# A change to a kernel

A Trainium2 kernel in raw Bass. Each change is traced through the code before it is run; then its result is given, and at the end why.

## The inputs

The reference program's inputs, by name, type and shape:

~~~text
L0_attn_x: float32 [2, 1024, 256]
L0_attn_norm_w: float32 [256]
L0_attn_norm_b: float32 [256]
L0_attn_x_proj_w: float32 [256, 256]
L0_attn_dt_proj_w: float32 [256, 128]
L0_attn_dt_proj_b: float32 [256]
L0_attn_A_log: float32 [256, 64]
L0_attn_D_param: float32 [256]
L0_attn_out_proj_w: float32 [256, 256]
L0_ffn_gate_w: float32 [64, 256]
L0_ffn_gate_bias: float32 [64]
L0_ffn_w_up_shared: float32 [256, 512]
L0_ffn_w_down_shared: float32 [512, 256]
L0_ffn_w1_experts: float32 [64, 256, 128]
L0_ffn_w2_experts: float32 [64, 128, 256]
~~~

## The kernel

This version passes the check below. Parts that the changes do not touch are left out, as marked.

~~~python
import numpy as np
import concourse.bass as bass
from concourse import mybir
from contextlib import ExitStack
P = 128
T = 2048
NBATCH = 2
L = T // NBATCH
D = 256
N = 64
RANK = 128
PERIOD = 64
EXPERTS, TOPK, GROUPS, TOPG = 64, 6, 8, 4
INTER, SHARED = 128, 512
SCALE = 2.5
EPS = 1e-5
BIG = 1e30
TT = T // P
BLK = 8
CH = D // BLK
PAIRS = CH // 2
SL = NBATCH * PAIRS
GRP = 8
PRE = 1
NPRE = PRE * SL
LATE = (BLK - 1) * SL + 3
COMB = 2
GATHER0 = 216
EARLY = LATE - 4 - GATHER0
ROW_AT = [225 + 2 * n for n in range(16)]
MBUF = 3
NPAIR = 80
SLOTS = SL // 2 * (BLK - 1 - PRE)
REST = 14
FIRST = 4
AHEAD, PER_SCAN = 32, 2
NMT = 2 * NPAIR
NXT = NMT
DLEAD, GLEAD, ULEAD = 2, 4, 3
SUB = 4
NPK = 4
NGS = 4
GSLEAD = 8
YPART = {1: (0, 6), 3: (6, 11), 5: (11, 16)}
YSPREAD = {0: (0, 2), 1: (2, 5), 2: (5, 7), 3: (7, 9), 4: (9, 12), 5: (12, 14), 6: (14, 16)}
assert LATE <= (BLK - 1) * SL + GSLEAD - 1 and NMT >= (T * TOPK + EXPERTS * (P - 1)) // P
PARTS = 3
ROWS = PARTS * 2 * SUB
RING = 18
AGAIN, AGAIN_STEP = 6 * SL + 16, 1
def state_space_and_experts(nc, x, xprojT, dtT, vecs, A_l, outT, gateT, gbias, w_up, w_down, w_exp, out):
    f32, bf16 = mybir.dt.float32, mybir.dt.bfloat16
    i32, u32 = mybir.dt.int32, mybir.dt.uint32
    ALU, ACT, AX = mybir.AluOpType, mybir.ActivationFunctionType, mybir.AxisListType
    ctx = ExitStack()
    with ctx:
        def sb(name, shape, dt=f32):
            return ctx.enter_context(nc.sbuf_tensor(name, shape, dt))
        def sem(name):
            return ctx.enter_context(nc.semaphore(name))
        pk_d = nc.dram_tensor("pk_d", (NBATCH * D // (2 * SUB), P, 512), bf16, kind="Internal").ap()
        xg_d = nc.dram_tensor("xg_d", (NXT * P, D), f32, kind="Internal").ap()
        xs_d = nc.dram_tensor("xs_d", (T, D), f32, kind="Internal").ap()
        yg_d = nc.dram_tensor("yg_d", (NMT * P, D), f32, kind="Internal").ap()
        g_d = nc.dram_tensor("g_d", (D, NBATCH, L), f32, kind="Internal").ap()
        ys_d = nc.dram_tensor("ys_d", (D, NBATCH, L), f32, kind="Internal").ap()
        map_d = nc.dram_tensor("map_d", (2 * P, 1), u32, kind="Internal").ap()
        X = sb("X", [P, TT, D])
        XN = sb("XN", [P, TT, D])
        xnT = sb("xnT", [P, 2, T])
        vec = sb("vec", [P, 2, 4])
        wn = sb("wn", [P, TT, TOPK])
        slot = sb("slot", [P, TOPK, TT], i32)
        emap = sb("emap", [1, 2 * P], u32)
        ident = sb("ident", [P, P])
# ... lines 76 to 78 left out
        CB = sb("CB", [P, NBATCH, PERIOD, 32])
        H = sb("H", [P, 2 * GRP, L])
        U = sb("U", [P, 4, L])
        GS = sb("GS", [P, 2, L])
        PK = sb("PK", [P, NPK, 512], bf16)
        sel = sb("sel", [P, SUB, P], bf16)
        YS = sb("YS", [P, 2, P])
        XG = sb("XG", [P, MBUF, 2, D])
        WE = sb("WE", [P, MBUF, 2, 2 * INTER + D])
        W1 = WE[:, :, :, 0:2 * INTER].rearrange("p a u (k i) -> p a u k i", k=2)
        W2 = WE[:, :, :, 2 * INTER:]
        XT = sb("XT", [P, 2, 2, P])
        RL = sb("RL", [P, 2, P])
        AS = sb("AS", [P, 2, P])
        YO = sb("YO", [P, MBUF, 2, D])
        ps = ctx.enter_context(nc.psum_tensor("ps", [P, 8, 512], f32))
# ... lines 95 to 123 left out
        OH = [H[:, 8 + k // 2, k % 2 * 512:(k % 2 + 1) * 512].bitcast(bf16) for k in range(TOPK)]
# ... lines 125 to 199 left out
        u_pool = sem("u_pool")
        scan_done = sem("scan_done")
        y_filled = sem("y_filled")
        y_evac = sem("y_evac")
# ... lines 204 to 216 left out
        fin_free = sem("fin_free")
        comb = sem("comb")
        scaled_ident = sem("scaled_ident")
        rows_summed = sem("rows_summed")
# ... lines 221 to 235 left out
        def row(n):
            n %= RING
            return WE[:, n // 4, n % 4 // 2, n % 2 * D:(n % 2 + 1) * D] if n < 12 else XG[:, (n - 12) // 2, n % 2, :]
        def at_least_0(value):
            return max(value, 0) if isinstance(value, int) else value
        def vector_tile(i):
            return i < NPRE or i >= LATE or i % 4 == 3
        def on_gpsimd(it, c):
            return not vector_tile(it * SL + c) if isinstance(it, int) else c % 4 != 3
        def by_gpsimd(it, c):
            if isinstance(it, int):
                return sum(not vector_tile(i) for i in range(it * SL + c))
            return (it - PRE) * (SL // 4 * 3) + c // 4 * 3 + min(c % 4, 3)
        def by_vector(it, c):
            if isinstance(it, int):
                return sum(vector_tile(i) for i in range(it * SL + c))
            return NPRE + (it - PRE) * (SL // 4) + c // 4
        def by_dma(it, c):
            if isinstance(it, int):
                return sum(not vector_tile(i) and i % 2 == 0 for i in range(it * SL + c))
            return (it - PRE) * (SL // 2) + (c + 1) // 2
        def by_act(it, c):
            if isinstance(it, int):
                return sum(not vector_tile(i) and i % 4 == 1 for i in range(it * SL + c))
            return (it - PRE) * (SL // 4) + (c + 2) // 4
        def dma_slot(c):
            return c // 2 % NGS
        def act_slot(c):
            return c // 4 % 2
        def g_rows_dma(it, c):
            return on_gpsimd(it, c) and c % 2 == 0
        def g_copy_act(it, c):
            return on_gpsimd(it, c) and c % 4 == 1
        def two_g(it, c):
            return isinstance(it, int) and (it * SL + c < NPRE or it * SL + c >= LATE)
        def half_g(it, c):
            return not two_g(it, c) and not on_gpsimd(it, c)
        def a_tile(c):
            return ps[:, 2 * (c % 2):2 * (c % 2) + 2, :].rearrange("p a c -> p (a c)")
        def copy_step(i, k):
            return {(NPRE + 1, 0): 28, (NPRE + 1, 1): 29, (NPRE + 5, 0): 30}.get((i, k), i - 8 + 2 * k)
        def copies(it, s):
            n = it * SL + s if isinstance(it, int) else 3 * SL + s
            return [(k, i - n + s) for i in range(n, n + 10) for k in range(2)
                    if NPRE <= i < LATE and i % 4 == 1 and copy_step(i, k) == n]
        def spread_out(it):
            return it == 0 or it == BLK - 1
        def scatters_until(i):
            return min(AHEAD + PER_SCAN * min(i + 1, SL - GLEAD) + max(i + 1 - SL + GLEAD, 0), TT * TOPK)
        def row_steps(i):
            t = max((t for t in range(TT) if ROW_AT[t] <= i), default=None)
            return (t, i - ROW_AT[t]) if t is not None and i - ROW_AT[t] < 2 else None
        def beyond(it, c):
            return isinstance(it, int) and it * SL + c >= BLK * SL
        PAIR_SLOT = [n for n in range(FIRST, SLOTS - 2) if (n - FIRST) % REST != REST - 1][:NPAIR]
        assert len(PAIR_SLOT) == NPAIR
        def pair_in(n):
            return PAIR_SLOT.index(n) if n in PAIR_SLOT else None
        def pairs_until(n):
            return sum(a <= n for a in PAIR_SLOT)
        def again_piece(it, s):
            n = it * SL + s - AGAIN
            return n // AGAIN_STEP if 0 <= n < TT * AGAIN_STEP and n % AGAIN_STEP == 0 else None
        def rows_in(s):
            return [(row_steps(s)[0], TOPK // 2 * row_steps(s)[1] + k) for k in range(TOPK // 2)] if row_steps(s) else []
        def sums(t):
            return ps[:, 6, 0:D]
        def rows_summed_in(s):
            return row_steps(s - 2)[0] if row_steps(s - 2) and row_steps(s - 2)[1] == 0 else None
        block = ctx.enter_context(nc.Block())
        JOBS = ([(kind, 2 * g + h, who) for g in range(4) for kind, who in (("xn2T", "dve"), ("xnT", "act")) for h in range(2)]
                + [("dpre", q, "act") for q in range(3)] + [("dt", q, "dve") for q in range(2)]
                + [("dpre", 3, "act")] + [("dt", q, "dve") for q in range(2, 4)]
                + [("logit", q, "act") for q in range(2)] + [("B", q, "act") for q in range(4)]
                + [("C", q, "dve") for q in range(2)]
                + [("prefix", q, "act") for q in range(4)] + [("dt", q, "dve") for q in range(4, 8)])
        JN = {(k, q): n for n, (k, q, _) in enumerate(JOBS)}
        def bank_user(n):
            return n - 8 if n < 36 else n - 4
        def job_bank(n):
            return n % 8 if n < 36 else n - 36
        assert JN["prefix", 0] == 32 and JN["dt", 4] == 36 and [job_bank(JN["B", q]) for q in (2, 3)] == [4, 5]
        SH_FIRST, SH_LAST = 12, 24
        def shared_bank(step):
            return 4 + step % 2 if step < SH_LAST else 6
        def evac_no(n):
            return sum(1 for _, _, c in JOBS[:n + 1] if c == JOBS[n][2])
        @block.sync
        def _(sp):
            xv = x.rearrange("(k p) d -> p k d", p=P)
# ... lines 326 to 339 left out
            def store_zeros(first, last):
                for c in range(first, last):
                    sp.dma_start(zr[:, 8 * c:8 * c + 8, :], zeros).then_inc(zeros_stored, 16)
# ... lines 343 to 348 left out
            def load_rates(block_no, b):
                sp.dma_start(Acur[:, b, :], Aneg[:, bass.ds(block_no * PAIRS, PAIRS)]).then_inc(s_acur[b], 16)
            def load_sub(block_no, q):
                sub = q // (PAIRS // SUB) * (D // (2 * SUB)) + q % (PAIRS // SUB)
                sp.dma_start(PK[:, q % NPK, :],
                             pk_d[bass.ds(block_no * (PAIRS // SUB) + sub, 1)].rearrange("s (c r) t -> (s r) c t", r=16))\
                    .then_inc(s_pk[q % NPK], 16)
            def load_g(block_no, c):
                b, pair = c // PAIRS % NBATCH, c % PAIRS
                for d2 in (1, 0):
                    sp.dma_start(gslot[dma_slot(c)][d2 * N:(d2 + 1) * N, :],
                                 g_d[bass.ds(block_no * CH + 2 * pair + d2, 1), b, :].broadcast_to((N, L)))\
                        .then_inc(s_gs[dma_slot(c)], 16)
# ... lines 362 to 398 left out
            def load_inputs(p):
                sp.dma_start(XG[:, p % MBUF, :, :],
                             xg_d[p * 2 * P:(p + 1) * 2 * P, :].rearrange("(u p) d -> p u d", p=P))\
                    .then_inc(s_mx[p % MBUF], 16)
            def experts_of(p):
                return [sp.value_load(emap[0:1, bass.ds(p * 2 + u, 1)], min_val=0, max_val=EXPERTS - 1)
                        for u in range(2)]
            def load_weights(es, p):
                for u in range(2):
                    sp.dma_start(WE[:, p % MBUF, u, :],
                                 w_exp[bass.ds(es[u], 1)].rearrange("e p n -> (e p) n")).then_inc(s_we[p % MBUF], 16)
            def store_group(F, blk, s):
                par = s // GRP % 2
                sp.wait_ge(y_evac, F + 1)
                b, half = (s // PAIRS), (s // GRP) % 2
                for d2 in range(2):
                    dst = ys_d.rearrange("(k w g q) b (r c) -> k w b q r g c", k=BLK, w=2, q=2, r=PERIOD)
                    dst = dst[bass.ds(blk, 1), half, b, d2].rearrange("k r g c -> (k r) g c")
                    src = YS[d2:P - 1 + d2:2, par, :].rearrange("r (g c) -> r g c", g=GRP)
                    sp.dma_start(dst, src).then_inc(s_ys[par], 16)
            def body(it, moe):
                for s in range(SL):
                    if it == 0 and s == 20:
                        sp.wait_ge(sh_copied, TT)
                        sp.dma_start(xs_d.rearrange("(k p) d -> p k d", p=P), X[:, :, :]).then_inc(xs_stored, 16)
                    if again_piece(it, s) is not None:
                        k = again_piece(it, s)
                        sp.dma_start(XN[:, k, :], xs_d[k * P:(k + 1) * P, :]).then_inc(x_again, 16)
                    if it == PRE and s == 2 * FIRST - 4:
                        sp.wait_ge(scattered, 16 * TT * TOPK)
                        for p in range(MBUF):
                            load_inputs(p)
                            load_weights(experts_of(p), p)
                    if s % PAIRS == 0:
                        if not beyond(it, s + PAIRS):
                            sp.wait_ge(scan_done, it * SL + s)
                            load_rates(it + s // PAIRS, 1 - s // PAIRS)
                    if s % SUB == 0:
                        q = s // SUB + NPK - 1
                        if not beyond(it, q * SUB):
                            sp.wait_ge(dt_bcast, it * SL + (q - NPK + 1) * SUB + 1)
                            load_sub(it + q // (SL // SUB), q % (SL // SUB))
                    c = s + GSLEAD
                    if not beyond(it, c) and g_rows_dma(it, c):
                        n = by_gpsimd(it, c - 2 * NGS)
                        sp.wait_ge(xs_stored, 16)
                        if not isinstance(n, int) or it * SL + c - 2 * NGS >= NPRE:
                            sp.wait_ge(u_pool, n + 3)
                        load_g(it + c // SL, c % SL)
                    if s % GRP == GRP - 1:
                        F = it * 4 + s // GRP - 1
                        if not (isinstance(F, int) and F < 0):
                            ps_, pblk = ((s - GRP), it) if s >= GRP else (s - GRP + SL, it - 1)
                            store_group(F, pblk, ps_)
                    if it == BLK - 1 and s == 2 * GRP - 1:
                        sp.wait_ge(u_pool, by_gpsimd(BLK, 0) + 2)
                        for par in range(2):
                            sp.wait_ge(s_ys[par], 32 * ((BLK - 1) * 2))
                        sp.dma_start(yT[:, 0, :, :], ys_d[0:P, :, :]).then_inc(s_y[0], 16)
                        sp.dma_start(yT[0:P - CH, 1, :, :], ys_d[P:D - CH, :, :]).then_inc(s_y[1], 16)
                    if it == BLK - 1 and s == 26:
                        for par in range(2):
                            sp.wait_ge(s_ys[par], 32 * (BLK * 2 - 1))
                        sp.dma_start(yT[P - CH:, 1, 0, :], ys_d[D - CH:D, 0, :]).then_inc(s_y[2], 16)
                    if moe and s % 2 == 1:
                        n = (it - PRE) * (SL // 2) + s // 2
                        done, taken = pair_in(n - 2), pair_in(n)
                        if done is not None and done + MBUF < NPAIR:
                            es = experts_of(done + MBUF)
                            sp.wait_ge(moe_L2, done + 2)
                            load_weights(es, done + MBUF)
                        if taken is not None and taken + MBUF < NPAIR:
                            sp.wait_ge(moe_T, taken + 1)
                            load_inputs(taken + MBUF)
                        if done is not None:
                            sp.wait_ge(moe_out, done + 3)
                            sp.dma_start(yg_d[done * 2 * P:(done + 1) * 2 * P, :].rearrange("(u p) d -> p u d", p=P),
                                         YO[:, done % MBUF, :, :]).then_inc(s_mo[done % MBUF], 16)
# ... lines 477 to 491 left out
            for par in range(MBUF):
                sp.wait_ge(s_mo[par], 16 + 16 * len(range(par, NPAIR, MBUF)))
                sp.wait_ge(s_mx[par], 16 * len(range(par, NPAIR, MBUF)))
                sp.wait_ge(s_we[par], 32 * len(range(par, NPAIR, MBUF)))
        @block.gpsimd
        def _(pool):
            nc.gpsimd.memset(CB[:, :, :, :], 0.0).then_inc(zero_set, 1)
            nc.gpsimd.memset(ident[:, :], 0.0).then_inc(pchain, 1)
            nc.gpsimd.memset(sel[:, :, :], 0.0).then_inc(pchain, 1)
            pool.wait_ge(pchain, 1)
            nc.gpsimd.affine_select(out=ident[:, :], in_=ident[:, :], compare_op=ALU.not_equal, fill=1.0,
                                    base=0, pattern=[[-1, P]], channel_multiplier=1).then_inc(consts, 1)
# ... lines 504 to 513 left out
            nc.gpsimd.iota(pid, pattern=[[P, 2]], base=0, channel_multiplier=1,
                           allow_small_or_imprecise_dtypes=True).then_inc(consts, 1)
            pool.wait_ge(pchain, 4)
            tv = tri.rearrange("p (g h) -> p g h", g=GROUPS)
            nc.gpsimd.affine_select(out=tv, in_=tv, compare_op=ALU.is_gt, fill=0.0, base=0,
                                    pattern=[[1, GROUPS], [-1, GROUPS]], channel_multiplier=0)\
                .then_inc(consts, 1)
            nc.gpsimd.affine_select(out=ltri, in_=ltri, compare_op=ALU.is_gt, fill=0.0, base=0,
                                    pattern=[[1, P]], channel_multiplier=-1).then_inc(consts, 1)
            pool.wait_ge(consts, 6)
            for a in range(PARTS):
                for g in range(4):
                    pool.wait_ge(sel_ready, 4 * a + g)
                    v = sel[32 * g:32 * g + 32, :, :].rearrange("p j (h n) -> p j h n", h=2)
                    nc.gpsimd.affine_select(out=v, in_=v, compare_op=ALU.not_equal, fill=1.0, base=-2 * SUB * a,
                                            pattern=[[-2, SUB], [-1, 2], [0, N]], channel_multiplier=1)\
                        .then_inc(sel_ready, 1)
            pool.wait_ge(sel_ready, 4 * PARTS)
            def scatter(n):
                k, t = n // TT, n % TT
                pool.indirect_dma_start(xg_d, bass.IndirectOffsetOnAxis(ap=slot[:, k, t:t + 1].bitcast(u32), axis=0),
                                        XN[:, t, :], None).then_inc(scattered, 16)
            def body(it):
                for s in range(SL):
                    c = s + GLEAD
                    if not beyond(it, c) and on_gpsimd(it, c):
                        rows = gslot[dma_slot(c)] if g_rows_dma(it, c) else GS[:, act_slot(c), :]
                        if g_rows_dma(it, c):
                            pool.wait_ge(s_gs[dma_slot(c)], (by_dma(it, c) - dma_slot(c)) * 32 // NGS + 32)
                        else:
                            pool.wait_ge(g_copied, 2 * by_act(it, c) + 2)
                        pool.wait_ge(scan_done, it * SL + c - 3)
                        b = c // PAIRS % NBATCH
                        nc.gpsimd.tensor_tensor(U[:, c % 4, :], rows, B2[:, b * L:(b + 1) * L],
                                                ALU.mult).then_inc(u_pool, 1)
                    if it <= PRE:
                        i = it * SL + s
                        due = range(scatters_until(i - 1), scatters_until(i))
                        if len(due):
                            pool.wait_ge(scan_done, i + 1)
                        for n in due:
                            scatter(n)
                    n = it * SL + s - GATHER0
                    if n == 0:
                        for par in range(MBUF):
                            pool.wait_ge(s_mo[par], 16 + 16 * len(range(par, NPAIR, MBUF)))
                    if 0 <= n < EARLY:
                        gather(n)
            def gather(n):
                t, k = n // TOPK, n % TOPK
                if t >= 3:
                    pool.wait_ge(rows_summed, t - 2)
                pool.indirect_dma_start(row(n), None, yg_d,
                                        bass.IndirectOffsetOnAxis(ap=slot[:, k, t:t + 1].bitcast(u32), axis=0))\
                    .then_inc(s_g[n % RING], 16)
            def weight(k):
                pool.wait_ge(oh_ready, TOPK)
                if k >= 2:
                    pool.wait_ge(wn_summed, k - 1)
                nc.gpsimd.tensor_tensor(weighted[k % 2], OH[k], sc, ALU.mult).then_inc(oh_sc, 1)
            for k in range(TOPK):
                weight(k)
            pool.wait_ge(slots_ready, 1)
            pool.wait_ge(zeros_stored, 16 * (NXT // 8 + 4))
            for n in range(AHEAD):
                scatter(n)
            for it in range(PRE):
                body(it)
            for it in range(PRE, BLK - 1):
                body(it)
            body(BLK - 1)
            for n in range(EARLY, TT * TOPK):
                gather(n)
        @block.scalar
        def _(act):
            act.wait_ge(stats_ready, 1)
            nc.scalar.activation(rstd[:, :, :], rtmp[:, :, :], ACT.Sqrt).then_inc(sqrt_ready, 1)
            for t in range(TT):
                act.wait_ge(xn_ready, t + 1)
                nc.scalar.activation(XN2[:, t, :], XN[:, t, :], ACT.Copy, scale=rstd[:, 1, t:t + 1]).then_inc(xn2_ready, 1)
            for q in range(8):
                act.wait_ge(job_done, JN["xnT", q] + 1)
                h, g4 = q % 2, q // 2
                nc.scalar.copy(xnT[:, h, 512 * g4:512 * g4 + 512], ps[:, job_bank(JN["xnT", q]), :])\
                    .then_inc(act_evac, 1)
            for q in range(4):
                n = JN["dpre", q]
                act.wait_ge(job_done, n + 1)
                nc.scalar.copy(dpre[:, 512 * q:512 * q + 512], ps[:, job_bank(n), :]).then_inc(act_evac, 1)
            def log_of_one_plus(q):
                act.wait_ge(exp_ready, q + 1)
                if q >= 2:
                    act.wait_ge(g_stored, 16 * 2)
                nc.scalar.activation(l_t[q % 2], e_t[q], ACT.Ln, bias=1.0).then_inc(ln_ready, 1)
            def exp_of(q):
                act.wait_ge(z_ready, q + 1)
                nc.scalar.activation(e_t[q], e_t[q], ACT.Exp).then_inc(exp_ready, 1)
            def first_part(q, kind):
                act.wait_ge(g_done if kind else dt_done, q + 1)
                if q >= 2:
                    act.wait_ge(parts_stored, 16 * 12)
                nc.scalar.copy(prt3[q % 2][:, 2 * kind, :], upper(l_t[q % 2] if kind else z_t[q]))\
                    .then_inc(first_g if kind else first_t, 1)
            def second_part(q, kind):
                act.wait_ge(rest_g if kind else rest_t, q + 1)
                nc.scalar.copy(prt3[q % 2][:, 2 * kind + 1, :], upper(u_t[q % 2] if kind else e_t[q]))\
                    .then_inc(second_g if kind else second_t, 1)
# ... lines 621 to 628 left out
            for q in range(2):
                n = JN["logit", q]
                act.wait_ge(job_done, n + 1)
                nc.scalar.activation(U[:, 2, q * 512:(q + 1) * 512], ps[:, job_bank(n), :], ACT.Exp, scale=-1.0)\
                    .then_inc(act_evac, 1)
            second_part(0, 0)
# ... lines 635 to 639 left out
            for q in range(4):
                n = JN["B", q]
                act.wait_ge(job_done, n + 1)
                nc.scalar.copy(B2[:, 512 * q:512 * q + 512], ps[:, job_bank(n), :]).then_inc(act_evac, 1)
            act.wait_ge(wend_in, 16)
            for h in range(2):
                nc.scalar.activation(dwo[:, h, :], wo[:, h, :], ACT.Copy, scale=vec[:, h, 3:4]).then_inc(dwo_ready, 1)
            def shared_steps(first, last):
                for s in range(first, last):
                    q, i = s // 8, s % 8
                    bank = ps[:, shared_bank(s), :]
                    if i < 4:
                        n = 4 * q + i
                        act.wait_ge(up_mm, n + 1)
                        nc.scalar.activation(bank, bank, ACT.Relu).then_inc(up_relu, 1)
                        act.wait_ge(up_relu, n + 1)
                        nc.scalar.activation(hid[i], bank, ACT.Square).then_inc(up_sq, 1)
                    else:
                        t = 4 * q + i - 4
                        act.wait_ge(sh_mm, t + 1)
                        nc.scalar.copy(X[:, t, :], bank[:, 0:D]).then_inc(sh_copied, 1)
            shared_steps(0, SH_FIRST)
            for q in range(4):
                n = JN["prefix", q]
                act.wait_ge(job_done, n + 1)
                dst = pos if q < 2 else tot
                nc.scalar.copy(dst[:, 512 * (q % 2):512 * (q % 2) + 512], ps[:, job_bank(n), :]).then_inc(act_evac, 1)
            shared_steps(SH_FIRST, 20)
            exp_of(2)
# ... lines 669 to 682 left out
            second_part(3, 1)
            def decay(it, c):
                b, pair = c // PAIRS % NBATCH, c % PAIRS
                if pair == 0:
                    act.wait_ge(s_acur[b], (it + c // SL + 1) * 16)
                act.wait_ge(dt_bcast, it * SL + c + 1)
                nc.scalar.activation(a_tile(c), a_tile(c), ACT.Exp, scale=Acur[:, b, pair:pair + 1]).then_inc(a_ready, 1)
            def turn(h, b, first, last):
                yv = yT[:, h, b, :].rearrange("p (r c) -> p c r", r=PERIOD)[:, first:last, :]
                zv = xnT[:, h, b * L:(b + 1) * L].rearrange("p (c r) -> p c r", r=PERIOD)[:, first:last, :]
                nc.scalar.copy(zv, yv).then_inc(y_turned, 1)
            def scale_ident(m):
                t, k = m // TOPK, m % TOPK
                if m == 0:
                    act.wait_ge(consts, 1)
                    act.wait_ge(slots_ready, 1)
                if m == 8:
                    act.wait_ge(s_mo[0], 16 + 16 * len(range(0, NPAIR, MBUF)))
                if t >= 2:
                    act.wait_ge(rows_summed, t - 1)
                nc.scalar.activation(scaled[m % len(scaled)], ident[:, :], ACT.Copy, scale=wn[:, t, k:k + 1])\
                    .then_inc(scaled_ident, 1)
            def keep_sum(t):
                act.wait_ge(rows_summed, t + 1)
                nc.scalar.copy(XN[:, t, :], sums(t)).then_inc(comb, 1)
            def evac_group(F, par):
                if isinstance(F, int) and F < 0:
                    return
                act.wait_ge(y_filled, F + 1)
                act.wait_ge(s_ys[par], at_least_0((F - par) * 16))
                nc.scalar.copy(YS[:, par, :], ps[:, 7, 0:P]).then_inc(y_evac, 1)
            def body(it, moe):
                for s in range(SL):
                    if rows_summed_in(it * SL + s) is not None:
                        keep_sum(rows_summed_in(it * SL + s))
                    if not beyond(it, s + DLEAD):
                        decay(it, s + DLEAD)
                    if it == 0 and s % 2 == 1 and SH_LAST + s // 2 < 2 * TT:
                        shared_steps(SH_LAST + s // 2, SH_LAST + s // 2 + 1)
                    i = s // 2
                    n = (it - PRE) * (SL // 2) + i
                    done, middle, taken = ((pair_in(n - k) if moe and s % 2 == 0 else None) for k in (2, 1, 0))
                    if done is not None:
                        outputs(done)
                    if middle is not None:
                        m = middle + 1
                        act.wait_ge(moe_L1, m)
                        nc.scalar.activation(RL[:, :, :], ps[:, 4, 0:2 * P].rearrange("p (u t) -> p u t", u=2), ACT.Relu)\
                            .then_inc(moe_relu, 1)
                        act.wait_ge(moe_relu, m)
                        act.wait_ge(moe_L2, m)
                        nc.scalar.activation(AS[:, :, :], RL[:, :, :], ACT.Square).then_inc(moe_sq, 1)
                    if taken is not None:
                        act.wait_ge(moe_T, taken + 1)
                        nc.scalar.copy(XT[:, :, :, :].rearrange("p u k t -> p (u k t)"), ps[:, 6, :]).then_inc(moe_xT, 1)
                    for k, c in copies(it, s):
                        act.wait_ge(ga_bcast, 2 * by_act(it, c) + k + 1)
                        if k == 0 and not (isinstance(it, int) and it * SL + c - 8 < NPRE):
                            act.wait_ge(u_pool, by_gpsimd(it, c - 8) + 3)
                        nc.scalar.copy(GS[:, act_slot(c), 512 * k:512 * k + 512], ps[:, 5, :]).then_inc(g_copied, 1)
                    if it == BLK - 1 and s in (20, 21):
                        if s == 20:
                            act.wait_ge(s_y[0], 16)
                        turn(0, s - 20, 0, PERIOD // 4)
                    if it == BLK - 1 and s == SL - 1:
                        act.wait_ge(s_y[1], 16)
                        act.wait_ge(s_y[2], 16)
                        turn(1, 0, 0, PERIOD // 4)
                    for t, k in rows_in(it * SL + s + 1):
                        scale_ident(t * TOPK + k)
                    if s % GRP == (7 if spread_out(it) else 5):
                        evac_group(it * 4 + s // GRP - 1, (s // GRP - 1) % 2)
            def outputs(p):
                act.wait_ge(moe_L2, p + 2)
                act.wait_ge(s_mo[p % MBUF], p // MBUF * 16 + 16)
                nc.scalar.copy(YO[:, p % MBUF, :, :].rearrange("p u d -> p (u d)"), ps[:, 6, :]).then_inc(moe_out, 1)
            for c in range(DLEAD):
                decay(0, c)
            for it in range(PRE):
                body(it, False)
            for it in range(PRE, BLK - 1):
                body(it, True)
            body(BLK - 1, False)
            for i in range(BLK * SL, ROW_AT[-1] + 3):
                if rows_summed_in(i) is not None:
                    keep_sum(rows_summed_in(i))
                for t, k in rows_in(i + 1):
                    scale_ident(t * TOPK + k)
            evac_group(BLK * 4 - 1, 1)
            act.wait_ge(s_y[3], 32)
            for c in (0, 8):
                turn(1, 1, c, c + 8)
        @block.vector
        def _(dve):
            count = [0]
            def link(ins):
                count[0] += 1
                ins.then_inc(chain, 1)
                dve.wait_ge(chain, count[0])
            V = nc.vector
            for k in range(TT):
                if k % 4 == 0:
                    dve.wait_ge(s_x[k // 4], 16)
                ins = V.bn_stats(st6[:, k, :], X[:, k, :])
                if k == TT - 1:
# ... lines 788 to 805 left out
            for q in range(8):
                n = JN["xn2T", q]
                dve.wait_ge(job_done, n + 1)
                h, g4 = q % 2, q // 2
                V.tensor_scalar(xn2T[:, h, 512 * g4:512 * g4 + 512], ps[:, job_bank(n), :], vec[:, h, 0:1], vec[:, h, 1:2],
                                ALU.mult, ALU.add).then_inc(dve_evac, 1)
            def steps_of_two(h):
                two = (2 * h, 2 * h + 1)
                for q in two:
# ... lines 815 to 817 left out
                    for c in range(2):
                        n = JN["dt", 2 * q + c]
                        dve.wait_ge(job_done, n + 1)
                        V.tensor_scalar(z_t[q][:, 512 * c:512 * c + 512], ps[:, job_bank(n), :], vec[:, h, 2:3], None, ALU.add)\
                            .then_inc(dve_evac, 1)
                    dve.wait_ge(dve_evac, evac_no(n))
                    V.scalar_tensor_tensor(e_t[q], z_t[q], -1.0, z_t[q], ALU.mult, ALU.min).then_inc(z_ready, 1)
                for q in two:
                    b = q % 2
# ... lines 827 to 831 left out
                for q in two:
                    b = q % 2
                    dve.wait_ge(ln_ready, q + 1)
                    link(V.tensor_tensor(l_t[b], l_t[b], u_t[b], ALU.subtract))
                    V.scalar_tensor_tensor(z_t[q], z_t[q], 0.0, l_t[b], ALU.max, ALU.add).then_inc(dt_done, 1)
                    dve.wait_ge(dt_done, q + 1)
                for q in two:
# ... lines 839 to 871 left out
            bc8 = lambda a: a.unsqueeze(2).broadcast_to((P, P, 8))
            link(V.tensor_reduce(g1, t8(scb), AX.X, ALU.max))
            link(V.tensor_tensor(t8(ra), t8(scb), bc8(g1), ALU.is_equal))
            V.tensor_reduce(g2, t8(ra), AX.X, ALU.add)
            link(V.scalar_tensor_tensor(rb, ra, -BIG, scb, ALU.mult, ALU.add))
            V.tensor_reduce(g3, t8(rb), AX.X, ALU.max)
            link(V.tensor_scalar(g2, g2, 1.5, -BIG, ALU.is_lt, ALU.mult))
            link(V.tensor_tensor(g2, g2, g1, ALU.add))
            link(V.tensor_tensor(g3, g3, g2, ALU.max))
            link(V.tensor_tensor(gs, g1, g3, ALU.add))
            v3 = lambda a: a.rearrange("p (t g h) -> p t g h", g=GROUPS, h=GROUPS)
# ... lines 883 to 896 left out
            for t in range(TT):
                ins = V.max(top[:, t, :], t64(scb)[:, t, :])
            link(ins)
            for t in range(TT):
# ... lines 901 to 905 left out
            dve.wait_ge(g_stored, 16 * 2)
            for k in range(TOPK):
                V.tensor_tensor(t64(OH[k]), iob, idf[:, :, k:k + 1].broadcast_to((P, TT, EXPERTS)),
                                ALU.is_equal).then_inc(oh_ready, 1)
            for k in range(TOPK):
                dve.wait_ge(oh_sc, k + 1)
                V.tensor_reduce(wn[:, :, k], t64(weighted[k % 2]), AX.X, ALU.add).then_inc(wn_summed, 1)
            dve.wait_ge(wn_summed, TOPK)
            wsum = small[:, 640:656]
            link(V.tensor_reduce(wsum, wn[:, :, :], AX.X, ALU.add))
            link(V.tensor_scalar(wsum, wsum, 1e-20, None, ALU.add))
            link(V.reciprocal(wsum, wsum))
            link(V.tensor_scalar(wsum, wsum, SCALE, None, ALU.mult))
            link(V.tensor_tensor(wn[:, :, :], wn[:, :, :], wsum.unsqueeze(2).broadcast_to((P, TT, TOPK)), ALU.mult))
            dve.wait_ge(act_evac, evac_no(JN["prefix", 3]))
            run = t64(rb)
# ... lines 922 to 938 left out
            for c in range(2):
                link(V.tensor_scalar(one, incl, pid[:, c:c + 1], None, ALU.is_le))
                link(V.tensor_reduce(small[:, 810 + c:811 + c], one, AX.X, ALU.add))
            link(V.tensor_scalar(small[:, 810:812], small[:, 810:812], float(EXPERTS - 1), None, ALU.min))
            V.tensor_copy(mapv[:, :], small[:, 810:812]).then_inc(map_ready, 1)
            dve.wait_ge(pos_ready, 1)
            def summed(k, src):
                return V.tensor_reduce(rc[:, 256 + 16 * k:272 + 16 * k], t64(src), AX.X, ALU.add)
            for k in range(TOPK):
                link(V.tensor_tensor(weighted[k % 2], OH[k], pos, ALU.mult))
                link(summed(k, weighted[k % 2]))
            V.tensor_copy(slot[:, :, :], rc[:, 256:256 + 96].rearrange("p (k t) -> p k t", k=TOPK))\
                .then_inc(slots_ready, 1)
            dve.wait_ge(zeros_stored, 16 * (NXT // 8 + 4))
            for b in range(2):
                n = JN["C", b]
                dve.wait_ge(job_done, n + 1)
                cv = CB[:, b, :, :].rearrange("p (j i) m -> p j (i m)", j=4)
                cp = ps[:, job_bank(n), 0:PERIOD].rearrange("p (j i) -> p j i", j=4)
                V.tensor_copy(cv[0:N, :, 0:511:34], cp[0:N, :, :])
                V.tensor_copy(cv[N:P, :, 1:512:34], cp[N:P, :, :]).then_inc(dve_evac, 1)
# ... lines 960 to 962 left out
            def product(it, c, k):
                b = c // PAIRS % NBATCH
                if two_g(it, c):
                    dve.wait_ge(g_bcast, 2 * by_vector(it, c) + 2)
                    V.tensor_tensor(U[:, c % 4, :].rearrange("p (a c) -> p a c", a=2), ps[:, 4:6, :],
                                    B2[:, b * L:(b + 1) * L].rearrange("p (a c) -> p a c", a=2), ALU.mult)\
                        .then_inc(g_used, 2)
                else:
                    dve.wait_ge(g_bcast, 2 * by_vector(it, c) + k + 1)
                    V.tensor_tensor(U[:, c % 4, 512 * k:512 * k + 512], ps[:, 4, :],
                                    B2[:, b * L + 512 * k:b * L + 512 * k + 512], ALU.mult).then_inc(g_used, 1)
            def scan(it, s):
# ... lines 975 to 987 left out
                V.tensor_tensor_scan(H[:, (s // GRP % 2) * GRP + s % GRP, :],
                                     a_tile(s), U[:, s % 4, :], 0.0, ALU.mult, ALU.add).then_inc(scan_done, 1)
            def body(it, moe):
                for s in range(SL):
                    scan(it, s)
                    if not beyond(it, s + 1) and half_g(it, s + 1):
                        product(it, s + 1, 1)
                    if not beyond(it, s + ULEAD) and not on_gpsimd(it, s + ULEAD):
                        product(it, s + ULEAD, 0)
# ... lines 997 to 1005 left out
            body(BLK - 1, False)
            dve.wait_ge(comb, TT)
            for t in range(TT):
                dve.wait_ge(fin_mm, t + 1)
# ... lines 1010 to 1012 left out
        def _(pe):
            mm = nc.tensor.matmul
            def shared_step(s):
                q, i = s // 8, s % 8
                o = ps[:, shared_bank(s), :]
                if s > SH_LAST:
                    if i <= 4:
# ... lines 1020 to 1044 left out
            for n, (kind, q, _) in enumerate(JOBS):
                if (kind, q) == ("prefix", 0):
                    pe.wait_ge(wsh_in, 32)
                    pe.wait_ge(act_evac, evac_no(JN["B", 3]))
                    for s in range(SH_FIRST):
                        shared_step(s)
                bank = ps[:, job_bank(n), :]
                last = bank_user(n)
                if n >= 8 and JOBS[last][2] == "act":
# ... lines 1054 to 1089 left out
                else:
                    if q == 0:
                        pe.wait_ge(oh_ready, TOPK)
                        pe.wait_ge(consts, 6)
                    for k in range(TOPK):
                        ins = mm(bank, ltri if q < 2 else onesb, OH[k][:, 512 * (q % 2):512 * (q % 2) + 512],
                                 start=(k == 0), stop=(k == TOPK - 1))
                ins.then_inc(job_done, 1)
            for s in range(SH_FIRST, SH_LAST):
# ... lines 1099 to 1101 left out
            def y_rows(F, s, first, last):
                b = s // PAIRS
                hb = H[:, (s // GRP % 2) * GRP:(s // GRP % 2) * GRP + GRP, :]\
                    .rearrange("p g (c r) -> p g c r", r=PERIOD)
                if first == 0:
                    pe.wait_ge(scan_done, (F + 1) * GRP)
                    pe.wait_ge(y_evac, F)
                for i in range(first, last):
                    for j in range(4):
                        o = ps[32 * j:32 * j + 32, 7, 0:P].rearrange("p (g c) -> p g c", g=GRP)
                        ins = mm(o, CB[:, b, 16 * j + i, :], hb[:, :, :, 16 * j + i], start=(i == 0), stop=(i == 15))
                if last == 16:
                    ins.then_inc(y_filled, 1)
            def parts_for(it, c):
                q = c // SUB
                pe.wait_ge(s_pk[q % NPK], (it * (SL // SUB // NPK) + q // NPK + 1) * 16)
            def spread(g, c, bank):
                return mm(ps[:, bank, :], sel[32 * g:32 * g + ROWS, c % SUB, :],
                          PK[32 * g:32 * g + ROWS, c // SUB % NPK, :], start=True, stop=True)
            def bcast_dt(it, c):
                parts_for(it, c)
                pe.wait_ge(scan_done, at_least_0(it * SL + c - 1))
                spread(0, c, 2 * (c % 2))
                spread(1, c, 2 * (c % 2) + 1).then_inc(dt_bcast, 1)
            def bcast_g(it, c, k):
                v = by_vector(it, c)
                parts_for(it, c)
                if two_g(it, c):
                    pe.wait_ge(g_used, 2 * v)
                    if it * SL + c >= LATE:
                        pe.wait_ge(moe_relu, NPAIR)
                        pe.wait_ge(g_copied, 2 * by_act(BLK, 0))
                    spread(2, c, 4)
# ... lines 1135 to 1138 left out
            def bcast_ga(it, c, k):
                a = by_act(it, c)
                parts_for(it, c)
                if isinstance(it, int) and it * SL + c == NPRE + 1:
                    pe.wait_ge(g_used, 2 * NPRE)
                if k or not isinstance(a, int) or a:
                    pe.wait_ge(g_copied, 2 * a + k)
                spread(2 + k, c, 5).then_inc(ga_bcast, 1)
            def body(it, moe):
                for s in range(SL):
                    i = s // 2
                    n = (it - PRE) * (SL // 2) + i
                    done, middle, taken = ((pair_in(n - k) if moe and s % 2 == 0 else None) for k in (2, 1, 0))
                    if not beyond(it, s + DLEAD):
                        bcast_dt(it, s + DLEAD)
                    for k, c in ((1, s + 2), (0, s + GLEAD)):
                        if not beyond(it, c) and half_g(it, c):
                            if moe and pairs_until(n - 1):
                                pe.wait_ge(moe_relu, pairs_until(n - 1))
                            elif isinstance(it, int) and it == BLK - 1:
                                pe.wait_ge(moe_relu, NPAIR)
                            bcast_g(it, c, k)
                    if s % 2 == 1:
                        for k, c in copies(it, s):
                            bcast_ga(it, c, k)
                    if done is not None:
                        second_layer(done, pairs_until(n - 1))
                    if middle is not None:
                        c = s + 3 - s % 4
                        pe.wait_ge(g_used, 2 * by_vector(it, c) + 1 + s % 4 // 2)
                        pe.wait_ge(moe_xT, middle + 1)
                        pe.wait_ge(s_we[middle % MBUF], middle // MBUF * 32 + 32)
                        for u in range(2):
                            for k in range(2):
                                ins = mm(ps[:, 4, u * P:(u + 1) * P], W1[:, middle % MBUF, u, k, :], XT[:, u, k, :],
                                         start=(k == 0), stop=(k == 1))
                        ins.then_inc(moe_L1, 1)
                    if taken is not None:
                        pe.wait_ge(s_mx[taken % MBUF], taken // MBUF * 16 + 16)
                        pe.wait_ge(moe_out, pairs_until(n - 2) + 2)
                        for k in range(4):
                            ins = nc.tensor.transpose(ps[:, 6, k * P:(k + 1) * P],
                                                      XG[:, taken % MBUF, k // 2, k % 2 * P:(k % 2 + 1) * P], ident[:, :])
                        ins.then_inc(moe_T, 1)
                    F = it * 4 + s // GRP - 1
                    parts = YSPREAD if spread_out(it) else YPART
                    if not (isinstance(F, int) and F < 0) and s % GRP in parts:
                        y_rows(F, (s // GRP * GRP - GRP) % SL, *parts[s % GRP])
                    if not beyond(it, s + GLEAD) and two_g(it, s + GLEAD):
                        bcast_g(it, s + GLEAD, 0)
                    if it == 0 and s % 2 == 0 and SH_LAST + s // 2 < 2 * TT:
                        shared_step(SH_LAST + s // 2)
                    for t, k in rows_in(it * SL + s):
                        add_row(t, k)
                    if s % 2 == 0:
                        for k, c in copies(it, s):
                            bcast_ga(it, c, k)
            def add_row(t, k):
                n = t * TOPK + k
                if n == 0:
                    pe.wait_ge(moe_out, NPAIR + 2)
                    pe.wait_ge(x_again, 16 * TT)
                if k == 0:
                    if t:
                        pe.wait_ge(comb, t)
                    mm(sums(t), ident[:, :], XN[:, t, :], start=True, stop=False)
                pe.wait_ge(scaled_ident, n + 1)
                pe.wait_ge(s_g[n % RING], 16 * (n // RING + 1))
                ins = mm(sums(t), scaled[n % len(scaled)], row(n), start=False, stop=(k == TOPK - 1))
                if k == TOPK - 1:
                    ins.then_inc(rows_summed, 1)
            def second_layer(p, copied):
                pe.wait_ge(moe_sq, p + 1)
                pe.wait_ge(moe_xT, copied)
                for u in range(2):
                    ins = mm(ps[:, 6, u * D:(u + 1) * D], AS[:, u, :], W2[:, p % MBUF, u, :], start=True, stop=True)
                ins.then_inc(moe_L2, 1)
            pe.wait_ge(sel_ready, 12)
            bcast_g(0, 0, 0)
            for c in range(DLEAD):
                bcast_dt(0, c)
            for c in range(1, GLEAD):
                bcast_g(0, c, 0)
            for it in range(PRE):
                body(it, False)
            for it in range(PRE, BLK - 1):
                body(it, True)
            body(BLK - 1, False)
            def project(t, h):
                return mm(ps[:, t % 7, 0:D], xnT[:, h, t * P:(t + 1) * P], wo[:, h, :], start=(h == 0), stop=(h == 1))
            for i in range(BLK * SL, ROW_AT[-1] + 2):
                for t, k in rows_in(i):
                    add_row(t, k)
            y_rows(BLK * 4 - 1, SL - GRP, 0, 16)
            pe.wait_ge(g_used, 2 * by_vector(BLK, 0))
            pe.wait_ge(g_copied, 2 * by_act(BLK, 0))
            pe.wait_ge(moe_out, NPAIR + 2)
            pe.wait_ge(y_turned, 3)
            for t in range(TT // 2):
                pe.wait_ge(out_ready, at_least_0(t - 6))
                if t == 6:
                    pe.wait_ge(comb, TT)
                project(t, 0)
                project(t, 1).then_inc(fin_mm, 1)
            for t in range(TT // 2, TT - 1):
                pe.wait_ge(out_ready, t - 6)
                project(t, 0)
            for t in range(TT // 2, TT - 1):
                pe.wait_ge(y_turned, 4 + t // 12)
                project(t, 1).then_inc(fin_mm, 1)
            pe.wait_ge(out_ready, TT - 7)
            project(TT - 1, 0)
            project(TT - 1, 1).then_inc(fin_mm, 1)
def kernel(**inputs):
    import concourse.bacc as _bacc
    from concourse.bass_utils import run_bass_kernel_spmd as _run
    a = {k.replace("L0_attn_", "").replace("L0_ffn_", ""): np.asarray(v) for k, v in inputs.items()}
    wp = a["x_proj_w"]
    wp = np.concatenate([wp[:RANK], wp[RANK:RANK + N], wp[RANK:RANK + N], wp[RANK + N:], wp[RANK + N:]])
    def rows(m):
        return m.reshape(2, P, -1).transpose(1, 0, 2)
# ... lines 1260 to 1275 left out
    args = [nc.dram_tensor(k, v.shape, mybir.dt.from_np(v.dtype), kind="ExternalInput").ap() for k, v in arrays.items()]
    args.append(nc.dram_tensor("out_dram", (T, D), mybir.dt.float32, kind="ExternalOutput").ap())
# ... lines 1278 to 1281 left out
~~~

## The check

Each version is built for the chip and then run in the instruction-level simulator with its race detector on. The run must end, and the outputs must be finite and agree with the reference within bounds. A version can fail by a data race, a semaphore race, a deadlock, NaN or inf, wrong values, a read of memory that it has not written, or a refusal by the build. The simulator fills memory that was never written with NaN and refuses most reads of bytes that still belong to an earlier tile.

## Change 1, to the kernel above

~~~diff
--- before.py
+++ after.py
@@ -1,3 +1,4 @@
+import math
 import numpy as np
 import concourse.bass as bass
 from concourse import mybir
@@ -23,15 +24,14 @@
 GRP = 8
 PRE = 1
 NPRE = PRE * SL
-LATE = (BLK - 1) * SL + 3
+LATE = 215
 COMB = 2
-GATHER0 = 216
-EARLY = LATE - 4 - GATHER0
-ROW_AT = [225 + 2 * n for n in range(16)]
+GATHER0 = 207
+PACE = 2.2
 MBUF = 3
 NPAIR = 80
 SLOTS = SL // 2 * (BLK - 1 - PRE)
-REST = 14
+REST = NPAIR + 1
 FIRST = 4
 AHEAD, PER_SCAN = 32, 2
 NMT = 2 * NPAIR
@@ -47,7 +47,7 @@
 PARTS = 3
 ROWS = PARTS * 2 * SUB
 RING = 18
-AGAIN, AGAIN_STEP = 6 * SL + 16, 1
+AGAIN, AGAIN_STEP = 2 * SL + 6, 8
 def state_space_and_experts(nc, x, xprojT, dtT, vecs, A_l, outT, gateT, gbias, w_up, w_down, w_exp, out):
     f32, bf16 = mybir.dt.float32, mybir.dt.bfloat16
     i32, u32 = mybir.dt.int32, mybir.dt.uint32
@@ -282,9 +282,11 @@
             return it == 0 or it == BLK - 1
         def scatters_until(i):
             return min(AHEAD + PER_SCAN * min(i + 1, SL - GLEAD) + max(i + 1 - SL + GLEAD, 0), TT * TOPK)
-        def row_steps(i):
-            t = max((t for t in range(TT) if ROW_AT[t] <= i), default=None)
-            return (t, i - ROW_AT[t]) if t is not None and i - ROW_AT[t] < 2 else None
+        def gathers_until(i):
+            beside = min(max(i + 1 - GATHER0, 0), LATE - 4 - GATHER0)
+            return min(beside + math.ceil(PACE * max(i + 5 - LATE, 0)), TT * TOPK)
+        def rows_until(i):
+            return gathers_until(i - 2)
         def beyond(it, c):
             return isinstance(it, int) and it * SL + c >= BLK * SL
         PAIR_SLOT = [n for n in range(FIRST, SLOTS - 2) if (n - FIRST) % REST != REST - 1][:NPAIR]
@@ -297,11 +299,11 @@
             n = it * SL + s - AGAIN
             return n // AGAIN_STEP if 0 <= n < TT * AGAIN_STEP and n % AGAIN_STEP == 0 else None
         def rows_in(s):
-            return [(row_steps(s)[0], TOPK // 2 * row_steps(s)[1] + k) for k in range(TOPK // 2)] if row_steps(s) else []
+            return [(n // TOPK, n % TOPK) for n in range(rows_until(s - 1), rows_until(s))]
         def sums(t):
-            return ps[:, 6, 0:D]
+            return ps[:, 6, t % 2 * D:(t % 2 + 1) * D]
         def rows_summed_in(s):
-            return row_steps(s - 2)[0] if row_steps(s - 2) and row_steps(s - 2)[1] == 0 else None
+            return next((t for t, k in rows_in(s - 1) if k == TOPK - 1), None)
         block = ctx.enter_context(nc.Block())
         JOBS = ([(kind, 2 * g + h, who) for g in range(4) for kind, who in (("xn2T", "dve"), ("xnT", "act")) for h in range(2)]
                 + [("dpre", q, "act") for q in range(3)] + [("dt", q, "dve") for q in range(2)]
@@ -553,11 +555,14 @@
                             pool.wait_ge(scan_done, i + 1)
                         for n in due:
                             scatter(n)
-                    n = it * SL + s - GATHER0
-                    if n == 0:
+                    i = it * SL + s
+                    if i == GATHER0:
                         for par in range(MBUF):
                             pool.wait_ge(s_mo[par], 16 + 16 * len(range(par, NPAIR, MBUF)))
-                    if 0 <= n < EARLY:
+                    due = range(gathers_until(i - 1), gathers_until(i))
+                    if len(due):
+                        pool.wait_ge(scan_done, i + 1)
+                    for n in due:
                         gather(n)
             def gather(n):
                 t, k = n // TOPK, n % TOPK
@@ -582,7 +587,7 @@
             for it in range(PRE, BLK - 1):
                 body(it)
             body(BLK - 1)
-            for n in range(EARLY, TT * TOPK):
+            for n in range(gathers_until(BLK * SL - 1), TT * TOPK):
                 gather(n)
         @block.scalar
         def _(act):
@@ -713,10 +718,10 @@
                 nc.scalar.copy(YS[:, par, :], ps[:, 7, 0:P]).then_inc(y_evac, 1)
             def body(it, moe):
                 for s in range(SL):
+                    if not beyond(it, s + DLEAD):
+                        decay(it, s + DLEAD)
                     if rows_summed_in(it * SL + s) is not None:
                         keep_sum(rows_summed_in(it * SL + s))
-                    if not beyond(it, s + DLEAD):
-                        decay(it, s + DLEAD)
                     if it == 0 and s % 2 == 1 and SH_LAST + s // 2 < 2 * TT:
                         shared_steps(SH_LAST + s // 2, SH_LAST + s // 2 + 1)
                     i = s // 2
@@ -763,7 +768,7 @@
             for it in range(PRE, BLK - 1):
                 body(it, True)
             body(BLK - 1, False)
-            for i in range(BLK * SL, ROW_AT[-1] + 3):
+            for i in range(BLK * SL, BLK * SL + 8):
                 if rows_summed_in(i) is not None:
                     keep_sum(rows_summed_in(i))
                 for t, k in rows_in(i + 1):
@@ -1199,8 +1204,8 @@
                     pe.wait_ge(moe_out, NPAIR + 2)
                     pe.wait_ge(x_again, 16 * TT)
                 if k == 0:
-                    if t:
-                        pe.wait_ge(comb, t)
+                    if t >= 2:
+                        pe.wait_ge(comb, t - 1)
                     mm(sums(t), ident[:, :], XN[:, t, :], start=True, stop=False)
                 pe.wait_ge(scaled_ident, n + 1)
                 pe.wait_ge(s_g[n % RING], 16 * (n // RING + 1))
@@ -1226,7 +1231,7 @@
             body(BLK - 1, False)
             def project(t, h):
                 return mm(ps[:, t % 7, 0:D], xnT[:, h, t * P:(t + 1) * P], wo[:, h, :], start=(h == 0), stop=(h == 1))
-            for i in range(BLK * SL, ROW_AT[-1] + 2):
+            for i in range(BLK * SL, BLK * SL + 8):
                 for t, k in rows_in(i):
                     add_row(t, k)
             y_rows(BLK * 4 - 1, SL - GRP, 0, 16)
~~~

### Trace

1. Hunks in order.
- `import math`: host arithmetic only.
- `LATE` 227 to 215, `GATHER0` 216 to 207, `PACE = 2.2`, and `EARLY`/`ROW_AT` removed: tile routing, gather and row schedule.
- `REST = NPAIR + 1`: `PAIR_SLOT`.
- `AGAIN, AGAIN_STEP` = 70, 8: when `XN` is reloaded, `x_again`.
- `gathers_until`, `rows_until`, `rows_in`, `rows_summed_in`: new schedule of gathers and rows.
- `sums(t)`: from `ps[:, 6, 0:D]` to alternate halves of bank 6.
- gpsimd body: gathers paced, with `scan_done` waits; the tail loop now starts at `gathers_until(255)`.
- scalar body: `decay` before `keep_sum`; tail range 256..263.
- `add_row`: `comb, t` for every t ≥ 1 becomes `comb, t - 1` for t ≥ 2.
- tensor tail range 256..263.

2. LATE. SL = 32, so 215 lies in `it = 6`, and 215 % 4 = 3 as 227 was. The last gpsimd tile is 214. The last copied tile (i % 4 == 1) is 213, with copy steps 205 and 207. Can a double-bank broadcast enter banks 4 and 5 too early? Tile 215 is broadcast at step 211, after `pe.wait_ge(moe_relu, NPAIR)`, `pe.wait_ge(g_copied, 2 * by_act(BLK, 0))` and `g_used, 2 * v`. Those cover every earlier reader. The `product` of 215 overwrites `U[3]` after scan 212; it waits `g_bcast`, and the tensor queue broadcasts 215 behind `bcast_dt(213)`, which waited for `scan_done` 212, so scan 211 is complete. Part of `bcast_g` and the waits in `scan` are left out and are not judged.

3. REST. `(n - 4) % 81 != 80`, cut by `[:NPAIR]`, keeps n = 4..83, 80 entries, so the assert holds. Pair 79 is taken at slot 83 (step 198), middle at 200, done at 202, stored by sync at 203. Does a continuous run break the three-deep buffers? `load_weights` for done+3 waits `moe_L2, done + 2`, `load_inputs` waits `moe_T, taken + 1`, and `outputs` waits `s_mo`. Each names the pair that frees its slot, gap or none.

4. AGAIN. Pieces now load at steps 70, 78, ..., 190. The earlier readers of `XN` include the scatters; sync passed `sp.wait_ge(scattered, 16 * TT * TOPK)` at step 36. The source `xs_d` is covered by `sp.wait_ge(xs_stored, 16)` in the earlier load path. The tensor queue waits `x_again, 16 * TT`. No printed line puts another writer into `XN` in that interval, so this closes on the printed lines.

5. Gather counts. `gathers_until`: 207→1, 208→2, 209→3, 210→4, 211→4+ceil(2.2)=7, 212→9, 213→11, 214→13, 216→18, 217→20, 251→95, 252→96. So the gpsimd tail is empty. Rows run two steps later: row 0 at step 209, and the last row in `rows_in(254)`. `rows_summed_in(255)` returns 15, inside the body, so all 16 tiles get a `keep_sum`. The tail loops over 256..263 do nothing.

6. Are the ring slots free? The first gather follows the `s_mo` waits at i == 207, so the `yg_d` stores have landed and the expert reads of `WE` and `XG` are past. Gather 18 (t = 3) waits `rows_summed, 1`; slot 0 held row 0, of tile 0. In general tile t waits for tile t-3, which is exactly 18 rows back. Closed by `pool.wait_ge(rows_summed, t - 2)`.

7. Deadlock? At step i the tensor queue issues `bcast_dt` for i+2 and the g broadcast before `add_row`. A row at step i needs a gather of step i-2, which waits for `scan_done` i-1. That is already met, because `bcast_dt` waited for i+1. Gather 18 at step 217 wants row 5, which is added at 213. On the scalar queue, `scale_ident` for step i runs at i-1 and needs tile t-2, at least two steps old. Of the tensor queue, `decay` ahead of `keep_sum` needs only the `bcast_dt` at the start of the same tensor step. Tile t starts at least two steps after tile t-2 ends, so `comb, t - 1` can be reached. No cycle.

8. `scaled`: its length and storage are left out. `rows_summed, t - 1` is unchanged and protects a ring of 12 or more; nothing more can be said.

9. `sums(t)` and the weaker wait. Question: can the tensor engine write bank 6 while the scalar engine reads it? Step 213 has `rows_in(213)` = rows 4, 5, 6. Row 5 is (0, 5): its matmul carries `ins.then_inc(rows_summed, 1)`. Row 6 is (1, 0): with t = 1 the test `if t >= 2` skips the wait altogether, and `mm(sums(1), ident, XN[:, 1, :], start=True)` writes `ps[:, 6, 256:512]`.

The scalar engine runs `keep_sum(0)` at step 214: `act.wait_ge(rows_summed, 1)`, then a copy out of `ps[:, 6, 0:256]`. Both instructions touch bank 6 on all 128 partitions.

10. Does another semaphore order them? Row 6 needs `scaled_ident, 7`. That increment comes from `scale_ident(6)`, issued at scalar step 212, before `keep_sum(0)` at 214. `s_g` comes from the gathers and knows nothing of the copy. Rows 7 and 8, added at step 214, use scaled identities 8 and 9, issued at scalar step 213, also before the copy. So after `rows_summed` = 1 the copy and the matmuls of rows 6 to 8 are free to overlap. The earlier code had `pe.wait_ge(comb, t)`, which made tile 1 wait for `keep_sum(0)`.

11. Do disjoint halves make it safe? For values, yes: tile 0 is complete before tile 1's `start=True`, and the clear drops bits, not data. But the Trainium skill's PSUM page states that a TensorE write and a ScalarE read in one bank and quadrant raise PSUM_COLLISION even at disjoint columns, and tells authors to guard by bank, not by address. This holds at a middle trip too: tile 2 waits `comb, 1`, which leaves `keep_sum(1)` unordered with it, and tile 15 leaves `keep_sum(14)`.

12. Remaining uses of bank 6. Its expert reads end with `outputs(79)`, and `pe.wait_ge(moe_out, NPAIR + 2)` precedes row 0. `project(6)` waits `comb, TT`. Both close.

13. Weighing. The routing, ring, reload and tail counts hold on the printed lines. The halves of bank 6 leave each tile's first matmuls unordered with the previous tile's scalar copy, from row 6 on, whatever the schedule; no wait covers it. A race detector that works by bank should report a PSUM conflict there. The remaining doubt is whether it judges by bytes instead, in which case the run would probably pass. The forecast is a data race.

Verdict before the run: it fails with a data race (chance of passing: 30 in 100).

### Result

The version failed with a data race.

~~~text
PsumBankConflict: PSUM bank conflict (core 0): Activation READ(ps) and the earlier PE WRITE(ps) both use PSUM bank 6, partitions 0-31, and nothing orders them: the earlier instruction is PE instruction #3455 and engine Activation is only synchronized with PE instructions through #3451.
Prior Instruction I-13586 :  PE Matmult wait:S[rows_gathered8]>=16 out=[dt.float32@ps_set+3328:[[4096, 128], [1, 256]]] in=[dt.float32@WE_set+2048:[[3072, 128], [1, 256]], dt.float32@YO_set:[[1536, 128], [1, 128]]] start_tensor_calc=False stop_tensor_calc=False tile_size=(128, 128) tile_position=(0, 0) 
Current Instruction I-6523 : ACT TensorCopy wait:S[rows_summed]>=1 out=[dt.float32@XN_set:[[4096, 128], [1, 256]]] in=[dt.float32@ps_set+3072:[[4096, 128], [1, 256]]]  update:S[comb]++1
~~~

## Trying a fix

Steps 9 to 11 found this. The PE write at 3328 with `rows_gathered8` is row 8, in tile 1's half; the Activation read at 3072 is `keep_sum(0)`, both bank 6. Tile 1 needs `comb` 1, and `keep_sum` must precede `decay` so that this wait can end.

~~~diff
--- before.py
+++ after.py
@@ -719,8 +719,8 @@
             def body(it, moe):
                 for s in range(SL):
+                    if rows_summed_in(it * SL + s) is not None:
+                        keep_sum(rows_summed_in(it * SL + s))
                     if not beyond(it, s + DLEAD):
                         decay(it, s + DLEAD)
-                    if rows_summed_in(it * SL + s) is not None:
-                        keep_sum(rows_summed_in(it * SL + s))
                     if it == 0 and s % 2 == 1 and SH_LAST + s // 2 < 2 * TT:
                         shared_steps(SH_LAST + s // 2, SH_LAST + s // 2 + 1)
@@ -1205,6 +1205,6 @@
                     pe.wait_ge(x_again, 16 * TT)
                 if k == 0:
-                    if t >= 2:
-                        pe.wait_ge(comb, t - 1)
+                    if t:
+                        pe.wait_ge(comb, t)
                     mm(sums(t), ident[:, :], XN[:, t, :], start=True, stop=False)
                 pe.wait_ge(scaled_ident, n + 1)
~~~

Every tile now waits for the previous copy out of bank 6. The new risk is a deadlock: at step 213 row 6 waits for `keep_sum(0)` of scalar step 214, while `decay` there needs the tensor engine's step 214. Copying first breaks that cycle; the identities for step 213 are issued at 212. The last tile still ends at 254 and its copy at 255. Left-out aliases and waits around `LATE` are the remaining doubt. Chance of passing: 87 in 100.

The patched version passed the check.

The run confirms that the strict `comb` wait and `keep_sum` ahead of `decay` together close the race; neither hunk was tested alone, and the patched version was not run on a chip. It is a cure. It gives up the overlap of a tile's matmuls with the previous tile's copy, so the halves of `sums` no longer serve one. The new order of `keep_sum` and `decay` is needed because in some steps, such as 213, the rows cross a tile boundary.

## Why change 1 failed

The Trainium skill's PSUM page decides the case: a TensorE write and a ScalarE read are to be ordered by bank and quadrant, not by columns. Before the change `pe.wait_ge(comb, t)` held every matmul of tile t behind the copy of tile t-1.

On a chip the results would go wrong when the two overlap: the PSUM page gives `PSUM_COLLISION` and wrong reads even at disjoint columns.

The trace in hindsight. The forecast was right. Steps 9 to 11 decided it: the skipped `comb` wait and the shared bank.

Step 10, "the copy and the matmuls of rows 6 to 8 are free to overlap", is false for row 6. `decay(216)` at scalar step 214 precedes `keep_sum(0)` and waits `dt_bcast` 217, which the tensor queue posts after row 6. Rows 7 and 8 are the unordered ones; row 9 needs `scaled_ident` 10, issued after the copy. Step 13's "from row 6 on" repeats the error: the first unordered row is row 7. Its "whatever the schedule; no wait covers it" is too strong for the same reason: rows of a tile that fall in the step which ends the tile before, such as rows 6 and 12, are ordered before the copy by that `dt_bcast` wait.

Step 13's doubt whether the detector "judges by bytes" is settled by the message: it goes by bank. Steps 2 and 8 left unseen lines open. The failing run did not settle them; the patched version passed with those lines unchanged.

To carry over. When an accumulator is split into two halves of one PSUM bank and the wait for its evacuation is loosened, check the order of the tensor engine's writes and the other engine's accesses, reads and writes alike, by bank and quadrant, not by columns. Include orders that come from other waits in either engine's queue.
